# A change to a kernel

A Trainium2 kernel in raw Bass. Each change is traced through the code before it is run; then its result is given, and at the end why.

## The inputs

From the reference program:

~~~python
kernel_name = 'mk_vit_tower_postln_d1_tok_img768_r4_7d75a7'
~~~

The reference program's inputs, by name, type and shape:

~~~text
x: float32 [64, 3, 224, 224]
L0_tok_cls_token: float32 [1, 1, 192]
L0_tok_W: float32 [192, 6912]
L0_tok_b: float32 [192]
L0_attn_W_attn: float32 [192, 576]
L0_attn_b_attn: float32 [576]
L0_attn_W_proj: float32 [192, 192]
L0_attn_b_proj: float32 [192]
L0_ffn_ln1_g: float32 [192]
L0_ffn_ln1_b: float32 [192]
L0_ffn_qkv_w: float32 [576, 192]
L0_ffn_proj_w: float32 [192, 192]
L0_ffn_proj_b: float32 [192]
L0_ffn_ln2_g: float32 [192]
L0_ffn_ln2_b: float32 [192]
L0_ffn_gate_w: float32 [8, 192]
L0_ffn_gate_b: float32 [8]
L0_ffn_w1: float32 [8, 768, 192]
L0_ffn_b1: float32 [8, 768]
L0_ffn_w2: float32 [8, 192, 768]
L0_ffn_b2: float32 [8, 192]
~~~

## The kernel

This version passes the check below. Parts that the changes do not touch are left out, as marked.

~~~python
from contextlib import ExitStack
import numpy as np
import concourse.bass as bass
from concourse import mybir
F32 = mybir.dt.float32
I32 = mybir.dt.int32
ALU = mybir.AluOpType
ACT = mybir.ActivationFunctionType
AX_X = mybir.AxisListType.X
P = 128
BATCH, CHANNELS, SIDE = 64, 3, 224
IMGS = BATCH * CHANNELS
# ... lines 13 to 16 left out
BINS = 16
BIN = CROP * CROP // BINS
CHUNKS = BIN // 2 // P
DIM = 192
SEQ = BINS + 1
RECORDS = FREQ * FREQ
RECORD = CHANNELS * 2 * BATCH
# ... lines 24 to 27 left out
TOKENS = BATCH * SEQ
HEADS, HEAD = 12, 16
KH = DIM // 2
HPH = HEADS // 2
UI = 8
UT = UI * SEQ
AUNITS = BATCH // UI
LANES = 4
LANE = P // LANES
HS = HPH * SEQ
# ... lines 38 to 40 left out
REST = DIM - P
# ... lines 42 to 49 left out
def constants():
# ... lines 51 to 61 left out
    by_step = lambda a: a.reshape(BINS // 2, 2, CHUNKS, P).transpose(3, 0, 2, 1).reshape(P, 2 * BINS // 2 * CHUNKS)
# ... lines 63 to 80 left out
    own_v = (np.arange(HS)[:, None] // SEQ == np.arange(DIM)[None, :] // HEAD % HPH).astype(np.float32)
    n = np.arange(P)
    e = np.arange(EXPERTS)
    return {"dft": dft, "rank_row": np.ascontiguousarray(rank_row), "swaps": swaps, "rank": rank, "causal": causal, "spread": spread, "own_v": own_v, "identity": np.eye(P, dtype=np.float32),
            "ring_pos": pe[1:].reshape(BINS // 2, 2, 1, DIM).repeat(BATCH, 2).transpose(1, 2, 0, 3).reshape(
                P, BINS // 2, DIM),
            "cls_pos": pe[None, 0],
            "own": (np.arange(KH)[:, None] // HEAD == np.arange(HPH)).astype(np.float32),
# ... lines 89 to 94 left out
def rank_pairs():
# ... lines 96 to 99 left out
    rec = (np.abs(kx) * FREQ + np.abs(ky)).reshape(BINS, BIN)
    sign = (ky * kx < 0).astype(np.int64).reshape(BINS, BIN)
    axis = ((ky == 0) | (kx == 0)).reshape(BINS, BIN)
# ... lines 103 to 114 left out
def patch_use():
    rec, _, first, second, fits = rank_pairs()
    patch_bin, patch_pair = np.nonzero(~fits)
    used = [max(np.flatnonzero(patch_bin // 2 == q), default=-1) // P for q in range(BINS // 2)]
    used = [int(max(used[:q + 1])) for q in range(BINS // 2)]
# ... lines 120 to 135 left out
HALF_BATCH = BATCH // 2
# ... lines 137 to 156 left out
def spectrum(nc, ctx, sem, xh, table, dft_in, power, w_tok, wt, wt_in, load_constants):
# ... lines 158 to 259 left out
    def program_tensor(pe):
        pe.wait_ge(dft_in_s, 16)
        def first_dft(u, j):
# ... lines 263 to 266 left out
            for i in range(2):
                for chunk in range(2):
                    for part in range(2):
                        x0 = ((j % UPG) * 2 + i) * SIDE + chunk * HALF
                        col = chunk * PAIR + part * FREQ
                        last = pe.matmul(ps1[0:HALF, j % 2, i, col:col + FREQ],
                                         fold[:, j // UPG % FOLD_RING, part, x0:x0 + HALF],
                                         dft[:, part * FREQ:(part + 1) * FREQ], start=True, stop=True)
            last.then_inc(dft1_done, 1)
        def second_dft(u, j):
# ... lines 277 to 281 left out
            for part in range(2):
                last = pe.matmul(out[:, :, part * FREQ:(part + 1) * FREQ], dft[:, FREQ:PAIR],
                                 src[:, 1, :, (1 - part) * FREQ:(2 - part) * FREQ], start=True, stop=True)
# ... lines 285 to 291 left out
    def program_scalar(act):
        def far_copy(u, j):
            act.wait_ge(dft1_done, u + 1)
            at_least(act, folded_done, u - 1)
            act.activation(far[:, j % 2], ps1[0:HALF, j % 2, :, PAIR:2 * PAIR], ACT.Copy).then_inc(far_done, 1)
        def odd_copy(u, j):
            act.wait_ge(dft2_done, u + 1)
            at_least(act, uv_done, u - 1)
            act.activation(odd[:, j % 2], ps2[0:FREQ, j % 2, 1, 0:2 * PAIR].rearrange("p (i c) -> p i c", i=2),
                           ACT.Copy).then_inc(odd_done, 1)
# ... lines 302 to 327 left out
    def program_vector(dve):
        def fold_columns(u, j):
            dve.wait_ge(far_done, u + 1)
            at_least(dve, dft2_done, u - A_RING + 1)
            near = ps1[0:HALF, j % 2, :, 0:PAIR]
            for part, op in ((0, ALU.add), (1, ALU.subtract)):
                last = dve.tensor_tensor(folded[:, j % A_RING, part], near, far[:, j % 2], op)
            last.then_inc(folded_done, 1)
        def fold_odd(g, j):
            dve.wait_ge(img_in[j % Y_RING], g // Y_RING * 16 + 16)
            at_least(dve, dft1_done, (g - FOLD_RING + 1) * UPG)
            dve.tensor_tensor(fold[:, j % FOLD_RING, 1], img[:, j % Y_RING, 0], img[:, j % Y_RING, 1], ALU.subtract
                              ).then_inc(odd_fold, 1)
        def combine(u, j):
            dve.wait_ge(odd_done, u + 1)
            if j % UPG == 0:
                at_least(dve, ss_done, u - (UV_RING - 1) * UPG)
            even = ps2[0:FREQ, j % 2, 0, 0:2 * PAIR].rearrange("p (i c) -> p i c", i=2)
            i0 = (j % UPG) * 2
            for part, op in ((0, ALU.subtract), (1, ALU.add)):
                last = dve.tensor_tensor(uv[:, j // UPG % UV_RING, part, i0:i0 + 2, :], even, odd[:, j % 2], op)
            last.then_inc(uv_done, 1)
        ODD = S2_LAG
        def step(t, j):
            if j % UPG == 0 and (not isinstance(t, int) or t + UPG < UNITS):
                fold_odd(t // UPG + 1, j // UPG + 1)
            if not isinstance(t, int) or t < UNITS:
                fold_columns(t, j)
            if not isinstance(t, int) or t >= ODD:
                combine(t - ODD, j - ODD)
        fold_odd(0, 0)
        pipeline(dve, step, BODY_U, [(BODY_U, UNITS - BODY_U, BODY_U)], UNITS + ODD)
    return program_sync, program_pool, program_tensor, program_scalar, program_vector, stored, root_done, half_stored, ring_stored, store_ring
STORED_OF = [int(ring_of(rank_pairs()[0][2 * q:2 * q + 2]).max()) for q in range(BINS // 2)]
def tokens_of_rings(nc, ctx, sem, rank_row, swaps, index_in, a, table, raw, wt, wt_in, x_all, spare, W, xT, spectrum_done, ring_done, store_ring):
    ps = W["psum"]
    sb = lambda name, shape, dt=F32: ctx.enter_context(nc.sbuf_tensor(name, shape, dt))
    RING, SCALED, SWAPPED = 6, 3, 3
    rows = sb("rows", [P, RING, 2, RECORD])
    scaled = sb("scaled", [P, SCALED, 2, RECORD])
    points = W["tT_all"].rearrange("p a n -> p (a n)").rearrange("p (r c s h f b) -> p r c s h f b", r=SWAPPED, c=CHANNELS, s=2, h=2, f=2)
    in_normed = W["normed"].rearrange("p t e -> p (t e)")
    ends_scaled = in_normed[:, 0:2 * RECORD].rearrange("p (t e n) -> p t e n", t=2, e=2)
    patch = in_normed[:, 2 * RECORD:4 * RECORD].rearrange("p (t d s b) -> p t d s b", t=2, d=2 * CHANNELS, s=2)
    tok = x_all[:, 0:BINS // 2, :]
    batchT = sb("batchT", [KH + 1, 2, 2, P])
    in_x = x_all.rearrange("p t e -> p (t e)")
    ends_of = [buf.rearrange("p (e n) -> p e n", e=2) for buf in (in_x[:, 0:2 * RECORD], in_x[:, 2 * RECORD:4 * RECORD],
                                                                  spare[:, 0:2 * RECORD], sb("ends", [P, 2 * RECORD])[:])]
    ends = lambda t: ends_of[t]
    q_all, k_own = W["q"], W["k_own"]
    ring_pos = W["z"].rearrange("p t e -> p (t e)")[:, 0:BINS // 2 * DIM].rearrange("p (q e) -> p q e", e=DIM)
    b_tok = sb("b_tok", [P, DIM])
    cls = sb("cls", [BATCH, DIM])
    cls_pos = sb("cls_pos", [BATCH, DIM])
    gathered = [sem(f"gathered{i}") for i in range(RING)]
    ends_in = [sem(f"ends_in{i}") for i in range(PATCHES)]
    patch_stored = [sem(f"patch_stored{i}") for i in range(2)]
    ends_scaled_done, patch_done = sem("ends_scaled_done"), sem("patch_done")
    scaled_done, points_done, points_used, tok_out = (
        sem("scaled_done"), sem("points_done"), sem("points_used"), sem("tok_out"))
# ... lines 389 to 395 stand in the diff
    LAST_PATCH, PATCH_OF = patch_use()
    ENDS_AT = {1: (0,), 5: (1,), CHUNKS: (2,), CHUNKS + 1: (3,)}
    KEEP_AT = {3: (0,), 6: (1,), CHUNKS + 2: (2,), CHUNKS + 3: (3,)}
    ORDER = [(q, chunk) for part in (range(PLAIN), range(PLAIN, CHUNKS)) for q in range(2) for chunk in part]
    LATER = CHUNKS - PLAIN
    def place_of(n):
        return ORDER[n] if n < len(ORDER) else divmod(n, CHUNKS)
    def batch_with(n, j, pair, at):
        if not isinstance(n, int):
            return pair if j % CHUNKS == at else None
        if n == CHUNKS + at + LATER:
            return 1
        return n // CHUNKS if n % CHUNKS == at and n // CHUNKS != 1 else None
    def columns_of(n, half):
        if not isinstance(n, int):
            return bass.ds(2 * n + half, 1)
        q, chunk = place_of(n)
        return bass.ds(2 * (q * CHUNKS + chunk) + half, 1)
    def by_pairs(eng, step):
        def pair(q, jq):
            for chunk in range(CHUNKS):
                step(q * CHUNKS + chunk, jq * CHUNKS + chunk, q)
        pipeline(eng, pair, 4, [(4, PAIRS, 2)], PAIRS)
    FINISH_AT, TURN_AT, COPY_AT, PROJECT_AT, K_AT, Q_AT, CLS_TURN_AT = 2, 3, 5, 6, 7, 8, 3
    def program_sync(sp):
        store_ring(sp, 0)
        store_ring(sp, 1)
        store_ring(sp, 2)
        sp.dma_start(ring_pos[:, :, :], a["ring_pos"]).then_inc(pos_in, 16)
        ones = a["all_ones"].rearrange("(h p) n -> h (p n)", h=2)[:, 0:xT.shape[2]]
        sp.dma_start(xT[KH:KH + 1], ones[None, :, :]).then_inc(W["pads_set"], 16)
        sp.wait_ge(cls_set, 2)
        sp.dma_start(raw.rearrange("(b s) e -> b s e", s=SEQ)[:, 0, :], cls[:, :]).then_inc(cls_stored, 16)
    def store_tokens(sp):
        sp.wait_ge(tok_out, PAIRS)
        by_half = raw.rearrange("(b s) e -> b s e", s=SEQ)[:, 1:SEQ, :].rearrange("b (q h) e -> h b q e", h=2)
        for half in range(2):
            sp.dma_start(by_half[half], tok[half * BATCH:(half + 1) * BATCH, :, :]).then_inc(tok_stored, 16)
    def program_pool(pool):
        pool.wait_ge(index_in, 32)
        spectrum_done(pool)
        ring_done(pool, 0)
        def patch_ends(t):
            ring_done(pool, PATCH_OF[t])
            for e in range(2):
                pool.indirect_dma_start(
                    out=ends(t)[:, e, :], out_offset=None, in_=table[0:RECORDS, :],
                    in_offset=bass.IndirectOffsetOnAxis(
                        ap=rank_row[:, 2 * STEPS + 2 * t + e, None], axis=0)).then_inc(ends_in[t], 16)
        def step(n, j):
            for t in ENDS_AT.get(j, ()):
                patch_ends(t)
            q, chunk = place_of(n)
            if chunk == 0:
                ring_done(pool, STORED_OF[q])
            if chunk == PLAIN:
                for t in range(LAST_PATCH[q] + 1):
                    pool.wait_ge(patch_stored[t % 2], 16 * (t // 2 + 1))
            at_least(pool, points_done, n - RING + 1)
            for half in range(2):
                pool.indirect_dma_start(
                    out=rows[:, j % RING, half, :], out_offset=None,
                    in_=table[0:RECORDS if chunk < PLAIN else RECORDS + P * (LAST_PATCH[q] + 1), :],
                    in_offset=bass.IndirectOffsetOnAxis(ap=rank_row[:, 2 * (q * CHUNKS + chunk) + half, None], axis=0)
                ).then_inc(gathered[j % RING], 16)
        for n in range(STEPS):
            step(n, n)
    def by_position(buf, first, count):
        return buf[0:KH, :, 0:TOKENS].rearrange("p h (b s) -> p h s b", s=SEQ)[:, :, bass.ds(first, count), :]
    def lanes_at(first, count):
        return xT[0:KH].rearrange("p h (b s) -> p h s b", s=LANE)[:, :, bass.ds(first, count), :]
    def program_tensor(pe):
        pe.wait_ge(wt_in, 16 * CHANNELS)
        def turn(b, j):
            if isinstance(b, int) and b == 0:
                pe.wait_ge(W["in"], W["in_n"])
                pe.wait_ge(cls_set, 2)
                source, rows_of = cls, BATCH
            else:
                pe.wait_ge(tok_out, b)
                pe.wait_ge(batch_set, b)
                source, rows_of = tok[:, b - 1, :], P
            for h in range(2):
                last = pe.transpose(ps[0:KH, 2, h * P:h * P + rows_of], source[:, h * KH:(h + 1) * KH],
                                    W["identity"][0:rows_of, 0:rows_of])
            last.then_inc(turned, 1)
        def project(b, j):
            pe.wait_ge(batch_set, b + 1)
# ... lines 484 to 493 stand in the diff
            if n == CLS_TURN_AT:
                turn(0, 0)
            b = batch_with(n, j, pair, TURN_AT)
            if b:
                turn(b, b)
            b = batch_with(n, j, pair, PROJECT_AT)
            if b is not None:
                project(b, b)
            if chunk == 0:
                at_least(pe, tok_out, q - 1)
            pe.wait_ge(points_done, n + 1)
            for c in range(CHANNELS):
                for s in range(2):
                    last = pe.matmul(ps[:, q % 2, 0:DIM],
                                     points[:, j % SWAPPED, c, s].rearrange("p h f b -> p (h f b)"), wt[:, c, s, chunk, :],
                                     start=(chunk == 0 and c == 0 and s == 0),
                                     stop=(chunk == CHUNKS - 1 and c == CHANNELS - 1 and s == 1))
            last.then_inc(points_used, 1)
        for n in range(STEPS):
            step(n, n, n // CHUNKS)
# ... lines 514 to 520 stand in the diff
                act.wait_ge(W["in"], W["in_n"])
            cls_batch = isinstance(b, int) and b == 0
            first, count = (0, 1) if cls_batch else (2 * b - 1, 2)
            n = count * BATCH
            act.wait_ge(turned, b + 1)
            part = ps[0:KH, 2, 0:2 * P].rearrange("p (h n) -> p h n", h=2)[:, :, 0:n]
            act.activation(lanes_at(first, count), part.rearrange("p h (s b) -> p h s b", b=BATCH), ACT.Copy)
            at_least(act, batch_mm, b)
            act.activation(batchT[0:KH, j % 2, :, 0:n], part, ACT.Copy).then_inc(batch_set, 1)
        def batch_q(b, j):
            cls_batch = isinstance(b, int) and b == 0
            first, count = (0, 1) if cls_batch else (2 * b - 1, 2)
            n = count * BATCH
            act.wait_ge(batch_mm, b + 1)
            part = ps[0:KH, 3, 0:2 * P].rearrange("p (h n) -> p h n", h=2)[:, :, 0:n]
            act.activation(by_position(q_all, first, count), part.rearrange("p h (s b) -> p h s b", b=BATCH), ACT.Copy
                           ).then_inc(q_out, 1)
        def store_patch(t):
            act.wait_ge(patch_done, 2 * (t + 1))
            act.dma_start(table[RECORDS + t * P:RECORDS + (t + 1) * P, :],
                          patch[:, t % 2].rearrange("p d s b -> p (d s b)")).then_inc(patch_stored[t % 2], 16)
        def scale_ends(t):
            act.wait_ge(ends_in[t], 32)
            at_least(act, patch_done, 2 * (t - 1))
            for e in range(2):
                act.activation(ends_scaled[:, t % 2, e, :].rearrange("p (d b) -> p d b", d=2 * CHANNELS),
                               ends(t)[:, e, :].rearrange("p (d s b) -> p d s b", d=2 * CHANNELS, s=2)[:, :, 1, :],
                               ACT.Identity, scale=swaps[:, 0, 2 * STEPS + 2 * t + e, None]).then_inc(ends_scaled_done, 1)
        def step(n, j, pair):
            for t in KEEP_AT.get(j, ()) if isinstance(n, int) else ():
                scale_ends(t)
            act.wait_ge(gathered[j % RING], n // RING * 32 + 32)
            at_least(act, points_done, n - SCALED + 1)
            for half in range(2):
                last = act.activation(scaled[:, j % SCALED, half, :].rearrange("p (d s b) -> p d s b", d=2 * CHANNELS, s=2),
                                      rows[:, j % RING, half, :].rearrange("p (d s b) -> p d s b", d=2 * CHANNELS, s=2
                                                                           )[:, :, ::-1, :], ACT.Identity,
                                      scale=swaps[:, 0, columns_of(n, half)])
            last.then_inc(scaled_done, 1)
            for t in KEEP_AT.get(j, ()) if isinstance(n, int) else ():
                store_patch(t)
            b = batch_with(n, j, pair, COPY_AT)
            if b is not None:
                batch_copies(b, b if isinstance(n, int) else j // CHUNKS)
            b = batch_with(n, j, pair, Q_AT)
            if b is not None:
                batch_q(b, b if isinstance(n, int) else j // CHUNKS)
        spectrum_done(act)
        for dst, src in ((b_tok[:, :], a["b_tok"].to_broadcast([P, DIM])),
                         (cls[:, :], a["cls"].to_broadcast([BATCH, DIM])),
                         (cls_pos[:, :], a["cls_pos"].to_broadcast([BATCH, DIM]))):
            act.dma_start(dst, src).then_inc(adds_in, 16)
# ... lines 573 to 579 stand in the diff
        dve.wait_ge(W["in"], W["in_n"])
        def add_cls():
            dve.wait_ge(adds_in, 48)
            dve.tensor_tensor(cls[:, :], cls[:, :], cls_pos[:, :], ALU.add).then_inc(cls_set, 1)
        def add_positions():
            dve.wait_ge(pos_in, 16)
            dve.tensor_tensor(ring_pos[:, :, :], ring_pos[:, :, :], b_tok[:, None, :].to_broadcast([P, BINS // 2, DIM]),
                              ALU.add).then_inc(cls_set, 1)
        def finish(q, j):
            if isinstance(q, int) and q == 0:
                dve.wait_ge(cls_set, 3)
            dve.wait_ge(points_used, CHUNKS + PLAIN if isinstance(q, int) and q == 0 else (q + 1) * CHUNKS)
            dve.tensor_tensor(tok[:, bass.ds(q, 1), :], ps[:, j % 2, None, 0:DIM], ring_pos[:, bass.ds(q, 1), :], ALU.add
                              ).then_inc(tok_out, 1)
        def batch_k(b, h):
            cls_batch = isinstance(b, int) and b == 0
            first, count = (0, 1) if cls_batch else (2 * b - 1, 2)
            n = count * BATCH
# ... lines 598 to 604 stand in the diff
                              W["own"][:, :, None, None].to_broadcast([KH, HPH, count, BATCH]), ALU.mult).then_inc(k_out, 1)
        def join_ends(t):
            at_least(dve, patch_stored[t % 2], t // 2 * 16)
            for e in range(2):
                dve.wait_ge(ends_scaled_done, 2 * t + e + 1)
                dve.scalar_tensor_tensor(
                    out=patch[:, t % 2, :, e, :],
                    in0=ends(t)[:, e, :].rearrange("p (d s b) -> p d s b", d=2 * CHANNELS, s=2)[:, :, 0, :],
                    scalar=swaps[:, 1, 2 * STEPS + 2 * t + e, None],
                    in1=ends_scaled[:, t % 2, e, :].rearrange("p (d b) -> p d b", d=2 * CHANNELS),
                    op0=ALU.mult, op1=ALU.add).then_inc(patch_done, 1)
        def step(n, j, pair):
            for t in KEEP_AT.get(j, ()) if isinstance(n, int) else ():
                join_ends(t)
            dve.wait_ge(scaled_done, n + 1)
            at_least(dve, points_used, n - SWAPPED + 1)
            for half in range(2):
                kept = rows[:, j % RING, half, :].rearrange("p (c f s b) -> p c f s b", f=2, s=2, b=HALF_BATCH)
                other = scaled[:, j % SCALED, half, :].rearrange("p (c f s b) -> p c f s b", f=2, s=2, b=HALF_BATCH)
                for f in range(2):
                    last = dve.scalar_tensor_tensor(out=points[:, j % SWAPPED, :, :, half, f, :], in0=kept[:, :, f],
                                                    scalar=swaps[:, 1, columns_of(n, half)], in1=other[:, :, f],
                                                    op0=ALU.mult, op1=ALU.add)
            last.then_inc(points_done, 1)
            if isinstance(n, int) and j == 1:
                add_cls()
            if isinstance(n, int) and j == CHUNKS - 1:
                add_positions()
            b = batch_with(n, j, pair, FINISH_AT)
            if b is not None and not (isinstance(b, int) and b == 0):
                finish(b - 1, b - 1 if isinstance(n, int) else j // CHUNKS - 1)
            for h in range(2):
                b = batch_with(n, j, pair, K_AT + h)
                if b is not None:
# ... lines 639 to 646 stand in the diff
        eng.wait_ge(turned, PAIRS + 1)
    return program_sync, program_pool, program_tensor, program_scalar, program_vector, done, store_tokens
LOGIT_BANK = (2, 5, 6)
def busy_work(pe, W, bank, count):
    wide = bank.rearrange("p (r n) -> p r n", n=P)
    for _ in range(count):
        pe.matmul(wide, W["identity"], W["all_ones"][:, None, :].to_broadcast([P, 4, P]), start=True, stop=True)
class Chain:
    def __init__(self, eng, sem, per):
        self.eng, self.sem, self.per = eng, sem, per
    def begin(self, item):
        self.base, self.n = item * self.per, 0
    def did(self, ins):
        self.n += 1
        return ins.then_inc(self.sem, 1)
    def wait(self):
        self.eng.wait_ge(self.sem, self.base + self.n)
    def end(self):
        assert self.n == self.per, self.n
def attention_buffers(sb, space):
    sizes = [AUNITS // 2 * UI * DIM, 2 * 2 * DIM, 4 * 2 * HEADS * SEQ, 2 * LANES * P, 2 * 2 * DIM]
    at = [sum(sizes[:n]) for n in range(6)]
    v_half = lambda buf: buf.rearrange("p (u r g e) -> p u r g e", u=AUNITS // 2, g=2, r=LANES)
    return {
        "v_own": [v_half(space[0:HS, at[0]:at[1]]), v_half(sb("v_own", [HS, sizes[0]])[:])],
        "v": space[:, at[1]:at[2]].rearrange("p (r n) -> p r n", r=2),
        "s": space[:, at[2]:at[3]].rearrange("p (r h t) -> p r h t", r=4, t=SEQ),
        "pT": space[0:HS, at[3]:at[4]].rearrange("p (r n) -> p r n", r=2),
        "o": space[:, at[4]:at[5]].rearrange("p (r h d) -> p r h d", r=2, d=HEAD),
        "mx": sb("mx", [P, AUNITS, 2 * HEADS]),
        "rs": sb("rs", [P, AUNITS, 2 * HEADS]),
        "st": sb("st", [P, TT, 6]),
        "mv": sb("mv", [P, TT, 2]),
        "st_next": sb("st_next", [P, TT, 6]),
        "mv_next": sb("mv_next", [P, TT, 2]),
    }
def inverse_root(pool, W, var, sem, done_before):
    pool.tensor_scalar(var, var, EPS, None, ALU.add).then_inc(sem, 1)
    pool.wait_ge(sem, done_before + 1)
    pool.tensor_tensor(var, var, W["minus_half"][:, :, None].to_broadcast([P, var.shape[1], 1]), ALU.pow
                       ).then_inc(sem, 1)
def statistics(dve, c, x, st, mv, sem):
    for t in range(c * 3, c * 3 + 3):
        last = dve.bn_stats(st[:, t, :], x[:, t, :])
    last.then_inc(sem, 1)
    dve.wait_ge(sem, 2 * c + 1)
    for t in range(c * 3, c * 3 + 3):
        last = dve.bn_aggr(mv[:, t, :], st[:, t, :])
    last.then_inc(sem, 1)
def normalise(dve, c, x, mv, out, powed, sem):
    dve.wait_ge(powed, 2 * (c + 1))
    for t in range(c * 3, c * 3 + 3):
        last = dve.tensor_scalar(out[:, t, :], x[:, t, :], mv[:, t, 0:1], mv[:, t, 1:2], ALU.subtract, ALU.mult)
    last.then_inc(sem, 1)
def attention(sem, name, W, B, layer, raw, x_all, ready):
    S = lambda n: sem(f"{name}_{n}")
    psum = W["psum"]
    xT, q, k_own, v_own, v, s, mx, rs = W["xT"], W["q"], W["k_own"], B["v_own"], B["v"], B["s"], B["mx"], B["rs"]
    pT, o, st, mv = B["pT"], B["o"], B["st"], B["mv"]
    L1 = layer == 1
    xin = W["normed"] if L1 else x_all
    z = W["z"] if L1 else x_all
    G = AUNITS
    SCORE_BANK, TURN_BANK, VALUE_BANK, V_BANK, BACK_BANK, OWN_BANK = 0, 1, 2, 3, 3, 4
    X_BANK, QK_BANK, OUT_BANK = 4, (6, 7, 1, 2), 4
    raw_in = [S(f"raw_in{c}") for c in range(NC)] if not L1 else None
    x_tr, xT_done, qk_mm, q_act, k_dve, k_act = [S(n) if L1 else None for n in (
        "x_tr", "xT", "qk_mm", "q_act", "k_dve", "k_act")]
    v_mm, v_out, own_mm, v_done = S("v_mm"), S("v_out"), S("own_mm"), S("v_done")
    t_tr, tT_done, twice = [S(n) if L1 else None for n in ("t_tr", "tT", "twice")]
    stat0, pow0 = [S(n) if not L1 else None for n in ("stat0", "pow0")]
# ... lines 718 to 722 left out
    def images_of(c):
        first, last = [min(BATCH, n * TC // SEQ) for n in (c, c + 1)]
        return first, BATCH if c == NC - 1 else last
# ... lines 726 to 734 left out
    def qk_complete(eng):
        if L1:
            eng.wait_ge(q_act, NC * 2)
            eng.wait_ge(k_dve, NC)
            eng.wait_ge(k_act, NC)
        else:
            eng.wait_ge(W["q_out"], BINS // 2 + 1)
            eng.wait_ge(W["k_out"], 2 * (BINS // 2 + 1))
# ... lines 743 to 756 left out
    def program_sync(sp):
        if not L1:
# ... lines 759 to 768 left out
    def program_pool(pool):
        pool.wait_ge(W["in"], W["in_n"])
        pool.wait_ge(W["fills_set"], 2)
        for c in range(NC if L1 else NC + 1):
# ... lines 773 to 775 left out
            if not L1 and c >= 1:
                pool.wait_ge(stat0, 2 * c)
                inverse_root(pool, W, B["mv_next"][:, c * 3 - 3:c * 3, 1:2], pow0, 2 * (c - 1))
            if L1:
                pool.wait_ge(z_done, 3 * (c + 1))
                part = slice(c * 3, c * 3 + 3)
                pool.tensor_tensor(x_all[:, part, :], z[:, part, :], x_all[:, part, :], ALU.add).then_inc(twice, 1)
    def program_tensor(pe):
        pe.wait_ge(W["in"], W["in_n"])
        def x_transposes(c):
            pe.wait_ge(xin_done, c + 1)
            for h in range(2):
                at_least(pe, xT_done, 2 * c - 1 + h if c else 0)
                for i in range(3):
                    last = pe.transpose(psum[0:KH, X_BANK + h, i * P:(i + 1) * P], xin[:, c * 3 + i, h * KH:(h + 1) * KH],
                                        W["identity"])
                last.then_inc(x_tr, 1)
        def projections(c):
            pe.wait_ge(xT_done, 2 * (c + 1))
            first, last_img = images_of(c)
            n = (last_img - first) * SEQ
            for t in (2, 3, 0, 1):
                if c and t < 2:
                    pe.wait_ge(q_act, 2 * c - 1 + t)
                elif c:
                    pe.wait_ge(k_dve if t == 2 else k_act, c)
                for h in range(2):
                    last = pe.matmul(psum[0:KH, QK_BANK[t], 0:n].rearrange("p (b s) -> p b s", s=SEQ),
                                     W["wqk"][:, h, t * KH:(t + 1) * KH], lanes[:, h, first:last_img, 0:SEQ],
                                     start=(h == 0), stop=(h == 1))
                last.then_inc(qk_mm, 1)
        def project_v(u):
            if L1:
                pe.wait_ge(xT_done, 2 * min(NC, -(-(u + 1) * UT // TC)))
            at_least(pe, v_out, u)
            at_least(pe, oT_done, u - 4)
            for g in range(2):
                for h in range(2):
                    rows = KH if L1 else KH + h
                    first = image(u, g, 0) * LANE
                    last = pe.matmul(psum[:, V_BANK, g * DIM:(g + 1) * DIM], xT[0:rows, h, first:first + P],
                                     W["wv"][0:rows, h, :], start=(h == 0), stop=(h == 1))
            last.then_inc(v_mm, 1)
        def own_values(u):
            if L1 and u == 0:
                qk_complete(pe)
            pe.wait_ge(v_out, u + 1)
            at_least(pe, v_done, u)
            for r in range(LANES):
                lane = slice(r * LANE, r * LANE + SEQ)
                last = pe.matmul(psum[0:HS, OWN_BANK + r, 0:2 * DIM], W["spread"][lane, :], v[lane, u % 2, :],
                                 start=True, stop=True)
            last.then_inc(own_mm, 1)
        def scores(u):
            if L1 and u == 0:
                reach = image(u, 1, LANES - 1) * SEQ + LANE
                c = next(c for c in range(NC) if images_of(c)[1] * SEQ >= reach)
# ... lines 833 to 838 stand in the diff
                    for r in range(LANES):
                        first = image(u, g, r) * SEQ
                        last = pe.matmul(psum[r * LANE:(r + 1) * LANE, SCORE_BANK, (g * 2 + h) * HS:(g * 2 + h + 1) * HS],
                                         q[:, h, first:first + LANE], k_own[:, h, :, first:first + SEQ],
                                         start=True, stop=True)
            last.then_inc(sc_mm, 1)
        def p_transposes(u):
            pe.wait_ge(exped, u + 1)
            at_least(pe, pT_done, u)
            for n in range(LANES):
                last = pe.transpose(psum[0:HS, TURN_BANK, n * P:(n + 1) * P],
                                    s[:, u % 4, n * HPH:(n + 1) * HPH, :].rearrange("p h t -> p (h t)"), W["identity"])
            last.then_inc(p_tr, 1)
        def values(u):
            pe.wait_ge(v_done, u + 1)
            pe.wait_ge(pT_done, u + 1)
            at_least(pe, o_done, u)
            for g in range(2):
                for h in range(2):
                    for r in range(LANES):
                        at = (g * 2 + h) * P + r * LANE
                        last = pe.matmul(psum[r * LANE:(r + 1) * LANE, VALUE_BANK, (g * 2 + h) * KH:(g * 2 + h + 1) * KH],
                                         pT[:, u % 2, at:at + LANE],
                                         v_own[u // (G // 2)][:, u % (G // 2), r, g, h * KH:(h + 1) * KH], start=True, stop=True)
            last.then_inc(av, 1)
        def o_transposes(u):
            pe.wait_ge(o_done, u + 1)
            pe.wait_ge(v_out, min(G, u + 5))
            at_least(pe, oT_done, u)
            for n in range(LANES):
                last = pe.transpose(psum[0:KH, BACK_BANK, n * P:(n + 1) * P],
                                    o[:, u % 2, n * HPH:(n + 1) * HPH, :].rearrange("p h d -> p (h d)"), W["identity"])
            last.then_inc(o_tr, 1)
        def out_projection(t):
            if t == 0:
                pe.wait_ge(W["pads_set"], 17)
                pe.wait_ge(v_done, G)
            pe.wait_ge(oT_done, output_units(t))
            at_least(pe, z_done, t - 3)
            for h in range(2):
                last = pe.matmul(psum[:, OUT_BANK + t % 4, 0:DIM], xT[0:KH + h, h, t * P:(t + 1) * P],
                                 W["wp"][0:KH + h, h, :], start=(h == 0), stop=(h == 1))
            last.then_inc(proj, 1)
        def t_transposes(c):
            pe.wait_ge(normed, c + 1)
            at_least(pe, tT_done, 2 * c)
            for h in range(2):
                for i in range(3):
                    last = pe.transpose(psum[0:KH, h, i * P:(i + 1) * P],
                                        W["normed"][:, c * 3 + i, h * KH:(h + 1) * KH], W["identity"])
            last.then_inc(t_tr, 1)
        def router_logits(c):
            pe.wait_ge(tT_done, 2 * (c + 1))
            for t in range(c * 3, c * 3 + 3):
                for h in range(2):
                    last = pe.matmul(psum[:, LOGIT_BANK[c], t * EXPERTS:(t + 1) * EXPERTS], W["tT"][:, h, t * P:(t + 1) * P],
                                     W["gate"][:, h, :], start=(h == 0), stop=(h == 1))
            last.then_inc(W["logits_mm"], 1)
        if L1:
            x_transposes(0)
            x_transposes(1)
            projections(0)
            x_transposes(2)
            projections(1)
# ... lines 903 to 909 stand in the diff
            pe.wait_ge(less, G)
            pe.wait_ge(o_done, G)
            pe.wait_ge(pT_done, G)
            for c in range(NC + 1):
                if c < NC:
                    busy_work(pe, W, psum[:, VALUE_BANK + 1, :], (1, 2, 0)[c])
                    t_transposes(c)
                if c >= 1:
                    router_logits(c - 1)
        else:
            pe.wait_ge(less, G)
            busy_work(pe, W, psum[:, SCORE_BANK, :], 7)
    def program_scalar(act):
        act.wait_ge(W["in"], W["in_n"])
        def copy_xT(c):
            for h in range(2):
                act.wait_ge(x_tr, 2 * c + h + 1)
                for at, img, count, pos, n in lane_parts(c):
                    last = act.activation(lanes[:, h, img:img + count, pos:pos + n],
                                          psum[0:KH, X_BANK + h, at:at + count * n].rearrange("p (b s) -> p b s", s=n),
                                          ACT.Identity, scale=W["g1"][:, h:h + 1], bias=W["b1"][:, h:h + 1])
                last.then_inc(xT_done, 1)
        def copy_q(c):
            first, last_img = images_of(c)
            for t in range(2):
                act.wait_ge(qk_mm, c * 4 + t + 3)
                act.activation(q[:, t, first * SEQ:last_img * SEQ], psum[0:KH, QK_BANK[t], 0:(last_img - first) * SEQ], ACT.Copy
                               ).then_inc(q_act, 1)
        def place_last_heads(c):
            first, last_img = images_of(c)
            act.wait_ge(qk_mm, c * 4 + 2)
            for i in range(HPH):
                last = act.activation(k_own[:, 1, i, first * SEQ:last_img * SEQ],
                                      psum[0:KH, QK_BANK[3], 0:(last_img - first) * SEQ], ACT.Identity,
                                      scale=W["own"][:, i:i + 1])
            last.then_inc(k_act, 1)
        def copy_v(u):
            act.wait_ge(v_mm, u + 1)
            at_least(act, own_mm, u - 1)
            act.activation(v[:, u % 2, :], psum[:, V_BANK, 0:2 * DIM], ACT.Copy).then_inc(v_out, 1)
        def exponent(u):
            act.wait_ge(less, u + 1)
            act.activation(s[:, u % 4], s[:, u % 4], ACT.Exp, scale=SCALE).then_inc(exped, 1)
        def copy_pT(u):
            act.wait_ge(p_tr, u + 1)
            at_least(act, av, u - 1)
            act.activation(pT[:, u % 2, :], psum[0:HS, TURN_BANK, 0:LANES * P], ACT.Copy).then_inc(pT_done, 1)
        def copy_oT(u):
            act.wait_ge(o_tr, u + 1)
            turned = psum[0:KH, BACK_BANK, 0:LANES * P].rearrange("p (g h r t) -> p h g r t", g=2, h=2, r=LANES)
            for h in range(2):
                last = act.activation(
                    xT[0:KH, h, u * UT:(u + 1) * UT].rearrange("p (g r t) -> p g r t", g=2, r=LANES),
                    turned[:, h, :, :, 0:SEQ], ACT.Copy)
            last.then_inc(oT_done, 1)
        if L1:
            copy_xT(0)
# ... lines 967 to 975 left out
        if L1:
            for c in range(NC):
                act.wait_ge(t_tr, c + 1)
                for h in range(2):
                    act.activation(W["tT"][:, h, c * TC:(c + 1) * TC], psum[0:KH, h, 0:TC], ACT.Identity,
                                   scale=W["g2"][:, h:h + 1], bias=W["b2"][:, h:h + 1]).then_inc(tT_done, 1)
# ... lines 982 to 985 left out
        for to, cols in ((slice(0, DIM), slice(0, DIM)), (slice(DIM, 2 * P), slice(P, DIM))):
# ... lines 987 to 991 left out
    def program_vector(dve):
        dve.wait_ge(W["in"], W["in_n"])
        def place_k(c):
# ... lines 995 to 997 left out
            dve.tensor_tensor(k_own[:, 0, :, first * SEQ:last_img * SEQ],
                              psum[0:KH, QK_BANK[2], None, 0:n].to_broadcast([KH, HPH, n]),
                              W["own"][:, :, None].to_broadcast([KH, HPH, n]), ALU.mult).then_inc(k_dve, 1)
        if L1:
            for c in range(NC):
                place_k(c)
        marks = 1 if L1 else 2
        def mask_and_max(u):
# ... lines 1006 to 1008 left out
            if not L1:
# ... lines 1010 to 1037 left out
        for c in range(NC + 1 if L1 else NC + 2):
            if c < NC:
                if not L1:
# ... lines 1041 to 1047 left out
            if 1 <= c <= NC:
                normalise(dve, c - 1, z, mv, W["normed"] if L1 else x_all, pow1, normed)
                if not L1:
                    dve.wait_ge(normed, c)
                    statistics(dve, c - 1, x_all, B["st_next"], B["mv_next"], stat0)
            if not L1 and c >= 2:
                normalise(dve, c - 2, x_all, B["mv_next"], W["normed"], pow0, xin_done)
        dve.wait_ge(normed, NC)
    def done(eng):
        eng.wait_ge(normed, NC)
        if L1:
# ... lines 1059 to 1061 left out
def experts(nc, ctx, sem, W, x_all, rows_n, acc, out, attention_done):
# ... lines 1063 to 1108 left out
    psum = W["psum"]
# ... lines 1110 to 1188 left out
    def program_tensor(pe):
        attention_done(pe)
        pe.wait_ge(W["in"], W["in_n"])
        busy_work(pe, W, psum[:, 3, :], 2)
# ... lines 1193 to 1196 left out
        last = pe.matmul(counts, W["all_ones"], earlier[:, (LEVELS - 1) % 2].rearrange("p t e -> p (t e)"),
                         start=False, stop=True)
# ... lines 1199 to 1212 left out
        busy_work(pe, W, psum[:, 3, :], 2)
# ... lines 1214 to 1222 left out
        def hidden(i, j):
# ... lines 1224 to 1230 left out
            for m in range(HT):
                part = slice(m % 2 * REST, (m % 2 + 1) * REST)
                last = pe.matmul(block_of(m), w1_now[part, j % 2, HIDDEN + m // 2 * P:HIDDEN + (m // 2 + 1) * P],
                                 rowT[part, j % 2, 1, :], start=False, stop=(m >= HT - 2))
# ... lines 1235 to 1246 left out
    def program_scalar(act):
# ... lines 1248 to 1250 left out
        for b in range(3):
            n = min(4, TT - 4 * b) * P
            act.activation(cwT[:, b * 4 * P:b * 4 * P + n], psum[0:EXPERTS, 3 + b, 0:n], ACT.Copy).then_inc(cwT_done, 1)
        act.activation(e21[:, 0:1], e21[:, 0:1], ACT.Gelu)
        def copy_rowT(i, j):
            act.wait_ge(x_tr, i + 1)
            at_least(act, h_mm, 2 * (i - 1))
            for k in range(2):
                act.activation(rowT[:, j % 2, k, :], psum[:, 0, k * P:(k + 1) * P], ACT.Identity,
                               scale=W["g2_rows"][:, k:k + 1], bias=W["be2_rows"][:, k:k + 1]).then_inc(rowT_done, 1)
# ... lines 1261 to 1270 left out
    def program_vector(dve):
        attention_done(dve)
        dve.wait_ge(W["in"], W["in_n"])
        def top_two(n):
            part = slice(n * 3, n * 3 + 3)
            dve.wait_ge(W["logits_mm"], n + 1)
            dve.tensor_tensor(logits[:, part, :], psum[:, LOGIT_BANK[n], n * 3 * EXPERTS:(n + 1) * 3 * EXPERTS].rearrange(
# ... lines 1278 to 1414 left out
INPUTS = ["dft", "rank_row", "swaps", "ring_pos", "cls_pos", "causal", "spread", "own_v", "identity", "own", "before", "all_ones", "iota",
# ... lines 1416 to 1418 left out
def build(nc, a, out):
# ... lines 1420 to 1424 left out
    with ExitStack() as ctx:
        sem = lambda name: ctx.enter_context(nc.semaphore(name))
        rank_row = ctx.enter_context(nc.sbuf_tensor("rank_row", list(a["rank_row"].shape), I32))
        swaps = ctx.enter_context(nc.sbuf_tensor("swaps", list(a["swaps"].shape), F32))
        index_in, wt_in = sem("index_in"), sem("wt_in")
        power = ctx.enter_context(nc.sbuf_tensor("power", [P, R_BUFS, FREQ * 2 * BATCH], F32))
        again = power[:].rearrange("p u n -> p (u n)")
        K_SIZE = HEADS * TOKENS
        W1_SIZE, W2_SIZE = EXPERTS * W1_COLS, EXPERTS * HT * DIM
        WT_SIZE = CHANNELS * 2 * CHUNKS * DIM
        WT_AT = R_BUFS * FREQ * 2 * BATCH - WT_SIZE
        k_own = again[0:KH, 0:K_SIZE].rearrange("p (a h t) -> p a h t", a=2, t=TOKENS)
# ... lines 1437 to 1448 left out
        for name, shape in (("identity", [P, P]), ("own", [KH, HPH]), ("before", [P, P]), ("all_ones", [P, P]),
# ... lines 1450 to 1453 left out
        for l in range(2):
            w = {}
            for n, rows, cols in (("wqk", KH + 1 - l, 2 * DIM), ("wv", KH + 1 - l, DIM), ("wp", KH + 1, DIM)):
# ... lines 1457 to 1460 left out
        loads.append((layers[0]["wqk"][KH:KH + 1, 1, :], a["bqk0"]))
# ... lines 1462 to 1481 left out
        psum = ctx.enter_context(nc.psum_tensor("psum", [P, 8, 512], F32))
# ... lines 1483 to 1486 left out
        xT, q = sb("xT", [KH + 1, 2, BATCH * LANE]), sb("q", [KH, 2, TPAD])
        shared.update(psum=psum, minus_half=minus_half[:, :], fills_set=fills_set, pads_set=pads_set,
                      tT=tT_all[0:KH], tT_all=tT_all[:], normed=sb("normed", [P, TT, DIM]),
                      z=sb("z", [P, TT, DIM]), xT=xT, q=q, k_own=k_own, q_out=sem("q_out"), k_out=sem("k_out"), logits_mm=sem("logits_mm"),
# ... lines 1491 to 1556 left out
def kernel(**inputs):
# ... lines 1558 to 1560 left out
    x = np.roll(i["x"], (BATCH // 2, CHANNELS // 2), axis=(0, 1))
# ... lines 1562 to 1588 left out
    out = nc.dram_tensor("out_0", (BATCH, SEQ, DIM), F32, kind="ExternalOutput").ap()
    build(nc, aps, out)
    return _run(nc, [feed], core_ids=[0]).results[0]["out_0"]
~~~

## The check

Each version is built for the chip and then run in the instruction-level simulator with its race detector on. The run must end, and the outputs must be finite and agree with the reference within bounds. A version can fail by a data race, a semaphore race, a deadlock, NaN or inf, wrong values, a read of memory that it has not written, or a refusal by the build. The simulator fills memory that was never written with NaN and refuses most reads of bytes that still belong to an earlier tile.

## Change 1, to the kernel above

~~~diff
--- before.py
+++ after.py
@@ -389,7 +389,7 @@
     tok_stored = sem("tok_stored")
     pos_in = sem("pos_in")
     adds_in, cls_set, cls_stored = sem("adds_in"), sem("cls_set"), sem("cls_stored")
-    turned, batch_set, batch_mm = sem("turned"), sem("batch_set"), sem("batch_mm")
+    turned, batch_set, batch_mm, keys_mm = sem("turned"), sem("batch_set"), sem("batch_mm"), sem("keys_mm")
     q_out, k_out = W["q_out"], W["k_out"]
     PAIRS = BINS // 2
     STEPS = PAIRS * CHUNKS
@@ -484,10 +484,12 @@
             at_least(pe, q_out, b)
             at_least(pe, k_out, 2 * b)
             n = BATCH if isinstance(b, int) and b == 0 else P
-            for t in range(4):
+            for t in (2, 3, 0, 1):
                 for h in range(2):
                     last = pe.matmul(ps[0:KH, 3 + t // 2, t % 2 * P:t % 2 * P + n], W["wqk"][0:KH + h, h, t * KH:(t + 1) * KH],
                                      batchT[0:KH + h, j % 2, h, 0:n], start=(h == 0), stop=(h == 1))
+                if t == 3:
+                    last.then_inc(keys_mm, 1)
             last.then_inc(batch_mm, 1)
         def step(n, j, pair):
             q, chunk = place_of(n)
@@ -514,7 +516,6 @@
         turn(PAIRS, PAIRS)
         busy_work(pe, W, ps[:, 7, :], 1)
         project(PAIRS, PAIRS)
-        busy_work(pe, W, ps[:, 7, :], 3)
     def program_scalar(act):
         def batch_copies(b, j):
             if isinstance(b, int) and b == 0:
@@ -573,7 +574,15 @@
         act.wait_ge(index_in, 32)
         by_pairs(act, step)
         batch_copies(PAIRS, PAIRS)
-        batch_q(PAIRS, PAIRS)
+        act.wait_ge(batch_mm, PAIRS + 1)
+        part = ps[0:KH, 3, 0:2 * P].rearrange("p (h n) -> p h n", h=2)
+        act.activation(by_position(q_all, 2 * PAIRS - 1, 2), part.rearrange("p h (s b) -> p h s b", b=BATCH), ACT.Copy
+                       ).then_inc(q_out, 1)
+        part = ps[0:KH, 5, 0:P].rearrange("p (s b) -> p s b", b=BATCH)
+        for i in range(HPH):
+            last = act.activation(by_position(k_own[:, 1], 2 * PAIRS - 1, 2)[:, i], part, ACT.Identity,
+                                  scale=W["own"][:, i:i + 1])
+        last.then_inc(k_out, 1)
     def program_vector(dve):
         dve.memset(batchT[KH:KH + 1, :, 1, :], 1.0).then_inc(cls_set, 1)
         dve.wait_ge(index_in, 32)
@@ -598,7 +607,7 @@
             if cls_batch and h == 0:
                 for r in range(len(RINGS_STORED)):
                     ring_done(dve, r)
-            dve.wait_ge(batch_mm, b + 1)
+            dve.wait_ge(keys_mm, b + 1)
             part = ps[0:KH, 4, h * P:h * P + n].rearrange("p (s b) -> p s b", b=BATCH)
             dve.tensor_tensor(by_position(k_own[:, h], first, count),
                               part[:, None, :, :].to_broadcast([KH, HPH, count, BATCH]),
@@ -639,8 +648,7 @@
                     batch_k(b, h)
         by_pairs(dve, step)
         finish(PAIRS - 1, PAIRS - 1)
-        for h in range(2):
-            batch_k(PAIRS, h)
+        batch_k(PAIRS, 0)
     def done(eng):
         eng.wait_ge(cls_stored, 16)
         eng.wait_ge(tok_stored, 32)
@@ -833,6 +841,8 @@
                 pe.wait_ge(q_act, 2 * (c + 1))
                 pe.wait_ge(k_dve, c + 1)
                 pe.wait_ge(k_act, c + 1)
+            if not L1 and u == 0:
+                qk_complete(pe)
             at_least(pe, less, u)
             for g in range(2):
                 for h in range(2):
@@ -903,7 +913,7 @@
             projections(2)
         else:
             pe.wait_ge(W["pads_set"], 17)
-            qk_complete(pe)
+            pe.wait_ge(W["q_out"], BINS // 2 + 1)
         by_units([(1, scores), (0, project_v), (1, own_values), (2, p_transposes), (3, values), (4, o_transposes)],
                  out_projection)
         if L1:
~~~

### Trace

1. The diff, hunk by hunk.
- Hunk 389: adds semaphore `keys_mm`.
- Hunk 484: `project` runs t in the order 2, 3, 0, 1, and the last matmul of t == 3 increments `keys_mm`. The output line, with banks `3 + t // 2`, is unchanged context.
- Hunk 514: drops three busy matmuls into bank 7 after the last `project`.
- Hunk 573: `batch_q(PAIRS, PAIRS)` is written out inline. ScalarE then does six activations from `ps[0:KH, 5, 0:P]` into `k_own[:, 1]` at positions 15 and 16, with one `k_out` increment.
- Hunk 598: `batch_k` waits on `keys_mm` in place of `batch_mm`.
- Hunk 639: VectorE runs only `batch_k(PAIRS, 0)` at the end.
- Hunks 833 and 903: in layer 0, `qk_complete` moves from the start of PE's attention part to the front of `scores(0)`, and only `q_out >= 9` is waited at the start.

2. Matmul order in `project`. BINS = 16, so PAIRS = 8 and b runs from 0 to 8. Each t has its own pair h = 0 with start=True and h = 1 with stop=True. t = 2 goes to bank 4 columns 0:128, t = 3 to bank 4 columns 128:256, t = 0 to bank 3 columns 0:128, t = 1 to bank 3 columns 128:256. Does the new order break an accumulation group? Each group opens and closes before the next opens, so a clear of the bits of a bank by a later group's first matmul touches only finished sums, whose data stay. Closed by `start=(h == 0), stop=(h == 1)`.

3. `keys_mm` counts. It is incremented once per `project`, attached to the h = 1 matmul of t == 3. After project(0) it is 1, after project(4) it is 5, after project(8) it is 9. `dve.wait_ge(keys_mm, b + 1)` at b = 0, 4, 8 needs 1, 5, 9. The Trainium skill's PSUM page states that matmuls start and complete in program order, so t = 2 and t = 3 are both finished at that point. Can VectorE in bank 4 meet PE in the same bank? PE is then writing t = 0 and 1 into bank 3. For b below 8 the next writer of bank 4 is project(b + 1), behind `at_least(pe, k_out, 2 * (b + 1))`; after project(8) it is `own_values(0)`, behind the wait of `qk_complete` in `scores(0)`. No collision.

4. Reuse of bank 3. ScalarE reads it after `batch_mm >= b + 1`, which comes from the last matmul of t == 1. The next `project` waits `q_out >= b + 1`. For b = 8, ScalarE waits `batch_mm >= 9` and then adds the ninth `q_out`. This is the old order of events for q.

5. `k_out` counts. Batches 0 to 7 give 2 each from VectorE, total 16. `batch_k(8, 0)` gives 1 and ScalarE gives 1, total 18. `qk_complete` waits `2 * (BINS // 2 + 1)` = 18. Can the ScalarE increment meet an earlier wait in place of one from VectorE? The highest wait inside `project` is 16 at b = 8, and the ScalarE increment follows `batch_mm >= 9`, which follows that `project`. The wait at 18 needs all of them. Neither a semaphore race nor a hang arises.

6. Operands of the new activations. The output is `by_position(k_own[:, 1], 2 * PAIRS - 1, 2)[:, i]`, positions 15 and 16, 96 partitions by 2 by 64. The input `part` is 96 by 2 by 64. The scale `W["own"][:, i:i + 1]` is [96, 1]. ScalarE may read PSUM and write SBUF. The same form with `scale=W["own"][:, i:i + 1]` and ACT.Identity appears in `place_last_heads`. The shapes agree.

7. Who writes bank 5? The new source is `ps[0:KH, 5, 0:P]`. The values wanted are t = 3 of batch 8, the second half of the keys. The only line that writes them is `ps[0:KH, 3 + t // 2, t % 2 * P:t % 2 * P + n]`, and with t = 3 it gives 3 + 1 = 4, columns 128:256. Does any other write of the token stage reach bank 5? `step` writes `ps[:, q % 2, 0:DIM]`, banks 0 and 1. `turn` writes bank 2. `project` writes banks 3 and 4. `busy_work` writes `ps[:, 7, :]`. None writes bank 5. The tail prints `turn(PAIRS, PAIRS)`, one busy matmul and `project(PAIRS, PAIRS)`, with no variant of `project` for the last batch. The removed `batch_k(PAIRS, 1)` read bank 4 at `h * P`, which is 128; nothing reads those columns now.

8. What does bank 5 hold? The spectrum stage indexes `ps1[0:HALF, j % 2, i, ...]` and `ps2[0:FREQ, j % 2, 1, 0:2 * PAIR]`, each two by two. If the last index selects a bank, these are four banks each, eight in all. The lines that allocate them are left out. The attention `psum` is `[P, 8, 512]`, the whole 16 KiB of a partition, so the two stages must share physical banks. The columns written run to 2 * PAIR, well past 128, over at least 97 rows, which covers KH = 96. On that reading bank 5 holds finite DFT sums from the last units. If a bank were left unwritten, it would be NaN, but the printed index pattern points to eight used banks.

9. Is the read of bank 5 a race? The first later writer is `own_values` with banks `OWN_BANK + r`, 4 to 7. In the `by_units` list, `scores` and `own_values` have the same offset 1, and `scores` stands first, so `scores(0)` with `qk_complete` precedes `own_values(0)` on PE. That wait of 18 includes ScalarE's increment, and on its strict FIFO the six activations are before it. Earlier spectrum writers are behind `spectrum_done(act)`. The stale read is ordered, so the race detector has nothing to report there.

10. The early start of layer 0. `project_v(0)` may now run before keys are complete. It writes bank 3, whose last reader is the q copy, covered by `pe.wait_ge(W["q_out"], BINS // 2 + 1)`. It reads `xT`, whose last copies were issued by ScalarE before the `batch_set` increment that PE awaited in `project(8)`. VectorE may still read bank 4, which `project_v` does not touch. `scores(0)` reads `q` and `k_own` after `qk_complete`. No fault here.

11. Overlay of `k_own` on `power`. ScalarE's write has no `ring_done` of its own. It follows `batch_mm >= 9`, hence `k_out >= 16`, hence VectorE's batch 0 with `ring_done(dve, r)` for every ring. Ordered.

12. Effect of the stale source. `k_own[:, 1]` at positions 15 and 16 of all 64 images gets unrelated DFT numbers times the head mask. `scores` with h = 1 uses them for heads 6 to 11. Softmax rows that see positions 15 and 16 are then wrong, and the error passes into the output projection and the top-two routing. The max subtraction suggested by `mask_and_max` keeps the exponent finite, though its body is left out.

13. Weighing. Counts, ordering and operand legality close. The certain fault on every schedule is the read of bank 5 while the keys stand in bank 4 columns 128:256. Since the bank most likely holds finite data of the spectrum stage, the forecast is wrong values; a NaN or an unwritten read is the lesser possibility, resting on the omitted PSUM layout.

Verdict before the run: it gives wrong values (chance of passing: 3 in 100).

### Result

The version read memory that it had not written, or went out of bounds.

~~~text
RuntimeError: Attempt to read data for psum tensor psum (id: 3) accessed memory that's potentially conflicting with
  - ps2 (line 169, 
~~~

## Trying a fix

Step 7 found this: project(PAIRS, PAIRS) leaves t == 3 in bank 4, columns 128:256, while ScalarE reads psum bank 5. The cut message names a read of psum over ps2; that bank therefore still belongs to ps2. The last project must write those keys into bank 5.

~~~diff
--- before.py
+++ after.py
@@ -486,6 +486,7 @@
             n = BATCH if isinstance(b, int) and b == 0 else P
             for t in (2, 3, 0, 1):
+                bank, at = (5, 0) if t == 3 and b == PAIRS else (3 + t // 2, t % 2 * P)
                 for h in range(2):
-                    last = pe.matmul(ps[0:KH, 3 + t // 2, t % 2 * P:t % 2 * P + n], W["wqk"][0:KH + h, h, t * KH:(t + 1) * KH],
+                    last = pe.matmul(ps[0:KH, bank, at:at + n], W["wqk"][0:KH + h, h, t * KH:(t + 1) * KH],
                                      batchT[0:KH + h, j % 2, h, 0:n], start=(h == 0), stop=(h == 1))
                 if t == 3:
~~~

Bank 5 columns 0:128 now receive the last second-half keys before batch_mm reaches 9, and VectorE keeps bank 4 to itself. Batches 0 to 7 and all counts stay as they were. Bank 5 is next written by own_values(0), after scores(0) has waited for k_out 18. The new write reuses ps2 memory, whose readers should be long finished, as for bank 4. The remaining risk is the earlier project_v(0) against left-out buffer overlays. Chance of passing: 90 in 100.

The patched version passed the check.

The run confirms that, with the last batch's t = 3 written to bank 5, all nine batches pass the check; the patched version was not run on a chip. The patch cures the fault, adds no wait and gives up no part of the change. It also keeps ScalarE's read out of bank 4, which VectorE reads for the same batch. No hunk was tested alone, and the remark about buffer overlays rests on left-out lines. The try's order of `scores(0)` before `own_values(0)` rests on the left-out body of `by_units`, and its words on the earlier readers of `ps2` and on bank 4 rest on the left-out spectrum stage. The run passing agrees with them.

## Why change 1 failed

The deciding rule is the check's: most reads of bytes that still belong to an earlier tile are refused, this one among them, whatever finite numbers they hold and however well the read is ordered. Before the change `batch_k` with h = 1 read bank 4 from column 128, the place that `project` had written under the same tensor.

A chip would be harmed too (not run). By the code the activations would put whatever bank 5 held, times the head mask, in place of the masked keys into `k_own[:, 1]` at positions 15 and 16 of every image.

The trace in hindsight. Step 7 found the cause. The forecast went wrong in steps 8 and 13. Step 8 noted that the spectrum stage and `psum` share physical banks, then asked only whether the stale numbers were finite. Step 9's "the race detector has nothing to report there" agrees with the message, which reports no race, but order does not make the read allowed. The refusal comes at the first read of such bytes, before any output can be compared. Step 13 then ranked an unwritten read as "the lesser possibility".

Step 7's "nothing reads those columns now" holds only for batch 8; `batch_k` with h = 1 still reads bank 4 from column 128 for batches 0 to 7. Step 2's column ranges are for n = 128; batch 0 uses 64 columns of each.

To carry over. When a reader is moved to another PSUM bank, evaluate the writer's bank expression for that operand. If no write under the same tensor name reaches the bytes read and they still belong to an earlier tensor, expect this checker to refuse the read before any wrong value is compared.
